# A change to a kernel

A Trainium2 kernel in raw Bass. Each change is traced through the code before it is run; then its result is given, and at the end why.

## The inputs

From the reference program:

~~~python
kernel_name = 'mk_lm_tower_d1_tok_ids1024_r4_f59bf0'
~~~

The reference program's inputs, by name, type and shape:

~~~text
x: int32 [16, 128]
L0_tok_base_weight: float32 [256, 8000]
L0_tok_lora_A: float32 [8000, 16]
L0_tok_lora_B: float32 [16, 256]
L0_attn_Wq: float32 [256, 256]
L0_attn_Wk: float32 [256, 256]
L0_attn_Wv: float32 [256, 512]
L0_attn_Wg: float32 [256, 512]
L0_attn_gk_w1: float32 [256, 16]
L0_attn_gk_w2: float32 [16, 256]
L0_attn_gk_b2: float32 [256]
L0_attn_g_norm_w: float32 [128]
L0_attn_Wo: float32 [512, 256]
L0_ffn_w1: float32 [8, 256, 704]
L0_ffn_w3: float32 [8, 256, 704]
L0_ffn_w2: float32 [8, 704, 256]
~~~

## The kernel

This version passes the check below. Parts that the changes do not touch are left out, as marked.

~~~python
import concourse.bass as bass
from concourse import mybir
from contextlib import ExitStack
B, S, D = 16, 128, 256
VOCAB, RANK = 8000, 16
H, DV, CHUNK = 4, 128, 64
DK = D // H
NV = H * DV
GATE_NORM, EPS = 16.0, 1e-5
E, F = 8, 704
P = 128
KT = D // P
TW = D + RANK
NP = B // 2
PT = 2 * S
FC = -(-F // P)
FT = F - (FC - 1) * P
POS = S // E
ET = B * POS
WCOLS = RANK + 2 * D + 2 * NV
C13 = KT * 2 * P
T13 = KT * 2 * FT
W13 = (FC - 1) * C13 + T13
RAW = W13 + FC * D
TABLE_LN_EXP, TABLE_SILU = 6, 18
def need(eng, sem, count):
    if isinstance(count, int) and count <= 0:
        return
    eng.wait_ge(sem, count)
def wait_apart(eng, sem, count, passed):
    need(eng, sem, count)
    eng.sem_inc(passed, 1)
def least(count, top):
    return min(count, top) if isinstance(count, int) else count
def layer_kernel(nc, ids, table, w_attn, w_o, lora_b, w2_bias, g_norm, w13, w2_main, w2_tail,
                 scratch, out):
    f32, f32r, i32 = mybir.dt.float32, mybir.dt.float32r, mybir.dt.int32
    ALU, ACT, AX = mybir.AluOpType, mybir.ActivationFunctionType, mybir.AxisListType
    ctx = ExitStack()
    with ctx:
        def sb(name, shape, dt=f32):
            return ctx.enter_context(nc.sbuf_tensor(name, shape, dt))
        def sem(name):
            return ctx.enter_context(nc.semaphore(name))
# ... lines 45 to 48 left out
        loraB_sb = sb("loraB_sb", [RANK, D])
        w2b_sb = sb("w2b_sb", [RANK + 1, D])
        gn_sb = sb("gn_sb", [P, 1])
        wa_hi = sb("wa_hi", [P, KT, WCOLS], f32r)
# ... lines 53 to 55 left out
        raw = [sb(f"raw{s}", [P, RAW]) for s in range(2)]
        e_hi = sb("e_hi", [P, RAW], f32r)
        e_lo = sb("e_lo", [P, RAW], f32r)
# ... lines 59 to 62 left out
        G = sb("G", [P, 2, TW])
        Hres = sb("Hres", [P, B, D])
# ... lines 65 to 69 left out
        mv2 = sb("mv2", [P, 2, 2])
        veps2 = sb("veps2", [P, 2])
        rstd2 = sb("rstd2", [P, 2])
# ... lines 73 to 75 left out
        loraT = sb("loraT", [RANK, PT])
        xgT = sb("xgT", [RANK + 1, PT])
# ... lines 78 to 93 left out
        xn2 = sb("xn2", [P, 2, D])
# ... lines 95 to 101 left out
        bank = [ctx.enter_context(nc.psum_tensor(f"bank{n}", [P, 512], f32)) for n in range(8)]
# ... lines 103 to 107 left out
        v_ps = bank[5]
        small_ps = bank[6]
        lora_ps = wo_ps = bank[7]
        g_ps = [bank[7], bank[6]]
        gu_ps = [bank[0], bank[1], bank[2]]
        y_ps = [bank[3], bank[4]]
        ids_in, ids_done, consts, gates_in, wa_in, wo_in, gn_in = map(
            sem, ["ids_in", "ids_done", "consts", "gates_in", "wa_in", "wo_in", "gn_in"])
        ids_sel = sem("ids_sel")
        gathered = [sem(f"gathered{t}") for t in range(2)]
        wa_hi_done, wa_lo_done, ones_done = sem("wa_hi_done"), sem("wa_lo_done"), sem("ones_done")
        lt_done, lt_copied, lora_done, h_done = sem("lt_done"), sem("lt_copied"), sem("lora_done"), sem("h_done")
        bn_done, mv_done, veps_done, rstd_done, xn_done = (
            sem("bn_done"), sem("mv_done"), sem("veps_done"), sem("rstd_done"), sem("xn_done"))
        xt_done, xhi_done, xlo_done = sem("xt_done"), sem("xhi_done"), sem("xlo_done")
        xg_done, xg_copied, z_done = sem("xg_done"), sem("xg_copied"), sem("z_done")
# ... lines 124 to 126 left out
        v_done, v_copied, g_done, silu_done = sem("v_done"), sem("v_copied"), sem("g_done"), sem("silu_done")
# ... lines 128 to 130 left out
        wo_done, h2_done, h2_stored = sem("wo_done"), sem("h2_done"), sem("h2_stored")
        bn2_done, mv2_done, veps2_done, rstd2_done, xn2_done = (
            sem("bn2_done"), sem("mv2_done"), sem("veps2_done"), sem("rstd2_done"), sem("xn2_done"))
        xt2_done, x2hi_done, x2lo_done = sem("xt2_done"), sem("x2hi_done"), sem("x2lo_done")
        raw_in = [sem(f"raw_in{s}") for s in range(2)]
        w13_hi_done, w13_lo_done = sem("w13_hi_done"), sem("w13_lo_done")
        w2_hi_done, w2_lo_done = sem("w2_hi_done"), sem("w2_lo_done")
# ... lines 138 to 144 left out
        def steps(eng, step):
            for i in (-1, 0, 1):
                step(i)
            with eng.Fori(2, NP - 1) as i:
                step(i)
            for i in (NP - 1, NP, NP + 1):
                step(i)
        def on(j):
            return not isinstance(j, int) or 0 <= j < NP
        def experts(eng, expert):
            expert(0, 0)
            expert(1, 1)
            with eng.Fori(1, E // 2) as pair:
                for s in range(2):
                    expert(pair * 2 + s, s)
        def chunk13(c):
            return (c * C13, C13 if c < FC - 1 else T13)
        def chunk2(c):
            return (W13 + c * D, D)
        def rows2(c):
            return P if c < FC - 1 else FT
        def raw_count(e, s):
            return (e // 2 + 1) * 48 if isinstance(e, int) else (e - s) * 24 + 48
        def x2_view(x2, j):
            return x2[:, :].rearrange("p (e kt i j) -> p kt e i j", e=E, kt=2 * KT, i=POS)[:, :, :, :, bass.ds(j, 1)].rearrange(
                "p kt e i j -> p kt e (i j)")
        def xt2_src():
            return xt2_ps[:, :].rearrange("p (kt e i) -> p kt e i", kt=2 * KT, e=E)
        @block.sync
        def _(sp):
            sp.dma_start(ids_raw[:, :], ids).then_inc(ids_in, 16)
            sp.dma_start(raw[1][:, 0:KT * WCOLS].rearrange("p (k n) -> p k n", k=KT),
                         w_attn.rearrange("(k p) n -> p k n", p=P)).then_inc(wa_in, 16)
            sp.dma_start(loraB_sb[:, :], lora_b).then_inc(gates_in, 16)
            sp.dma_start(w2b_sb[:, :], w2_bias).then_inc(gates_in, 16)
            sp.dma_start(gn_sb[:, :], g_norm).then_inc(gn_in, 16)
            sp.dma_start(raw[1][:, KT * WCOLS:KT * WCOLS + H * D].rearrange("p (h n) -> p h n", h=H),
                         w_o.rearrange("(h p) n -> p h n", p=P)).then_inc(wo_in, 16)
            def load_expert(e, s):
                sp.dma_start(raw[s][:, 0:W13], w13[e, :, :]).then_inc(raw_in[s], 16)
                sp.dma_start(raw[s][:, W13:W13 + (FC - 1) * D], w2_main[e, :, :]).then_inc(raw_in[s], 16)
                sp.dma_start(raw[s][0:FT, W13 + (FC - 1) * D:RAW], w2_tail[e, :, :]).then_inc(raw_in[s], 16)
            load_expert(0, 0)
            sp.wait_ge(wa_lo_done, 3)
            load_expert(1, 1)
            def store_h2(j):
                sp.wait_ge(h2_done, j + 1)
                sp.dma_start(scratch[:, :, bass.ds(j, 1), :].rearrange("t p j d -> p t (j d)"),
                             Hres[:, bass.ds(j * 2, 2), :]).then_inc(h2_stored, 16)
            with sp.Fori(0, NP) as j:
                store_h2(j)
            sp.wait_ge(h2_stored, 16 * NP)
            def load_residual(e, s):
                sp.dma_start(h_res[:, s, :].rearrange("p (t d) -> p t d", t=2),
                             scratch[:, bass.ds(e * POS, POS), :, :].rearrange("t i j d -> (i j) t d")
                             ).then_inc(res_in[s], 16)
            def store_out(e, s):
                sp.wait_ge(y_done, e + 1)
                sp.dma_start(out[e, :, :] if isinstance(e, int) else
                             out[bass.ds(e, 1), :, :].rearrange("e p n -> p (e n)"),
                             y_out[:, s, :]).then_inc(stored[s], 16)
            sp.wait_ge(x2lo_done, NP)
            load_residual(0, 0)
            load_residual(1, 1)
            def expert(e, s, last=False):
                if not last:
                    sp.wait_ge(w13_lo_done, (e + 1) * FC)
                    sp.wait_ge(w2_lo_done, (e + 1) * FC)
                    if isinstance(e, int):
                        load_expert(e + 2, s)
                    else:
                        sp.dma_start(raw[s][:, 0:W13], w13[bass.ds(e + 2, 1), :, :].rearrange("e p n -> p (e n)")).then_inc(raw_in[s], 16)
                        sp.dma_start(raw[s][:, W13:W13 + (FC - 1) * D], w2_main[bass.ds(e + 2, 1), :, :].rearrange("e p n -> p (e n)")).then_inc(raw_in[s], 16)
                        sp.dma_start(raw[s][0:FT, W13 + (FC - 1) * D:RAW], w2_tail[bass.ds(e + 2, 1), :, :].rearrange("e p n -> p (e n)")).then_inc(raw_in[s], 16)
                store_out(e, s)
                if not last:
                    load_residual(e + 2, s)
            with sp.Fori(0, E // 2 - 1) as pair:
                for s in range(2):
                    expert(pair * 2 + s, s)
            for s in range(2):
                expert(E - 2 + s, s, last=True)
            for s in range(2):
                sp.wait_ge(stored[s], 16 * (E // 2))
        @block.gpsimd
        def _(pool):
            def select(n, tile, op, fill, base, step, channel):
                pool.wait_ge(consts, n)
                nc.gpsimd.affine_select(out=tile, in_=tile, compare_op=op, fill=fill, base=base,
                                        pattern=[[step, P]], channel_multiplier=channel).then_inc(consts, 1)
            select(5, ident[:, :], ALU.not_equal, 1.0, 0, -1, 1)
            select(6, mask[:, :], ALU.is_ge, 0.0, 0, 1, -1)
            select(7, cum_w[0:CHUNK, :], ALU.is_ge, -1.0 / GATE_NORM, 0, 1, -1)
            select(8, cum_w[CHUNK:P, :], ALU.is_ge, 0.0, -CHUNK, 1, -1)
            pool.wait_ge(consts, 9)
            pool.wait_ge(ids_done, 3)
            def gather(j):
                if on(j):
                    for t in range(2):
                        need(pool, gathered[t], 16 * j)
                    nc.gpsimd.tensor_copy(ids_now[:, :], ids_ok[:, bass.ds(j * 2, 2)]).then_inc(ids_sel, 1)
                    need(pool, h_done, j)
                    need(pool, lt_done, j)
                    wait_apart(pool, ids_sel, j + 1, pool_passed)
                    for t in range(2):
                        nc.gpsimd.indirect_dma_start(
                            G[:, t, :], None, table,
                            bass.IndirectOffsetOnAxis(ap=ids_now[:, t:t + 1], axis=0)).then_inc(gathered[t], 16)
            def split_first(c):
                a, n = chunk13(c)
                pool.wait_ge(w13_hi_done, c + 1)
                nc.gpsimd.tensor_tensor(e_lo[:, a:a + n], raw[0][:, a:a + n],
                                        e_hi[:, a:a + n].bitcast(f32), ALU.subtract).then_inc(w13_lo_done, 1)
            def step(i):
                if on(i - 2):
                    j = i - 2
                    need(pool, rstd2_done, j)
                    wait_apart(pool, mv2_done, j + 1, pool_passed)
                    nc.gpsimd.tensor_scalar(veps2[:, :], mv2[:, :, 1], 1.0, EPS, ALU.mult, ALU.add).then_inc(veps2_done, 1)
                    pool.wait_ge(veps2_done, j + 1)
                    need(pool, xn2_done, j)
                    nc.gpsimd.tensor_tensor(rstd2[:, :], veps2[:, :], minus_half[:, 0:2], ALU.pow).then_inc(rstd2_done, 1)
                if on(i + 1):
                    j = i + 1
                    need(pool, rstd_done, j)
                    wait_apart(pool, mv_done, j + 1, pool_passed)
                    nc.gpsimd.tensor_scalar(veps[:, :], mv[:, :, 1], 1.0, EPS, ALU.mult, ALU.add).then_inc(veps_done, 1)
                    pool.wait_ge(veps_done, j + 1)
                    need(pool, xn_done, j)
                    nc.gpsimd.tensor_tensor(rstd[:, :], veps[:, :], minus_half[:, 0:2], ALU.pow).then_inc(rstd_done, 1)
                    gather(j + 1)
                if on(i - 1):
                    j = i - 1
                    for t in range(2):
                        need(pool, rr_done, 2 * j + t - 1)
                        wait_apart(pool, ss_done, 2 * j + t + 1, pool_passed)
                        nc.gpsimd.tensor_scalar(ms[:, t, :], ss[:, t, :], 1.0 / DV, EPS, ALU.mult, ALU.add).then_inc(ms_done, 1)
                        pool.wait_ge(ms_done, 2 * j + t + 1)
                        need(pool, og_done, 2 * j + t - 1)
                        nc.gpsimd.tensor_tensor(rr[:, t, :], ms[:, t, :], minus_half[:, 0:H], ALU.pow).then_inc(rr_done, 1)
            gather(0)
            for i in (-1, 0, 1):
                step(i)
            for c in range(FC):
                split_first(c)
            with pool.Fori(2, NP - 2) as i:
                step(i)
            for i in (NP - 2, NP - 1, NP, NP + 1):
                step(i)
            def expert(e, s):
                for c in range(FC):
                    a, n = chunk13(c)
                    pool.wait_ge(w13_hi_done, (e + 1) * FC + c + 1)
                    nc.gpsimd.tensor_tensor(e_lo[:, a:a + n], raw[1 - s][:, a:a + n],
                                            e_hi[:, a:a + n].bitcast(f32), ALU.subtract).then_inc(w13_lo_done, 1)
            with pool.Fori(0, E // 2 - 1) as pair:
                for s in range(2):
# ... lines 302 to 304 left out
        def _(act):
            def copy(dst, src):
                return nc.scalar.activation(dst, src, ACT.Copy)
            def table_set(n):
                act.add_instruction(mybir.InstLoadActFuncSet(
                    name=nc.get_next_instruction_name(), engine=mybir.EngineType.Activation, act_func_set_id=n))
            table_set(TABLE_LN_EXP)
            wa_raw = raw[1][:, 0:KT * WCOLS].rearrange("p (k n) -> p k n", k=KT)
            act.wait_ge(wa_in, 16)
            copy(wa_hi[:, :, 0:RANK + 2 * D], wa_raw[:, :, 0:RANK + 2 * D]).then_inc(wa_hi_done, 1)
            def step(i):
                en, fw, bk, cc = i + 1, i, i - 1, i - 2
                if on(fw):
                    j = fw
                    act.wait_ge(xt_done, j + 1)
                    need(act, v_done, 2 * j)
                    copy(x_hi[:, :, :].rearrange("p k n -> p (k n)"), xt_ps[:, :]).then_inc(xhi_done, 1)
                if on(en):
                    j = en
                    act.wait_ge(lt_done, j + 1)
                    need(act, lora_done, j)
                    copy(loraT[:, :], small_ps[0:RANK, 0:PT]).then_inc(lt_copied, 1)
                if isinstance(i, int) and i == -1:
                    copy(wa_hi[:, :, RANK + 2 * D:], wa_raw[:, :, RANK + 2 * D:]).then_inc(wa_hi_done, 1)
                if on(fw):
                    j = fw
                    act.wait_ge(xg_done, j + 1)
                    act.wait_ge(ones_done, 1)
                    need(act, z_done, j)
                    copy(xgT[0:RANK, :], small_ps[0:RANK, PT:2 * PT]).then_inc(xg_copied, 1)
                def square(t):
                    j = bk
                    act.wait_ge(pv_done, 2 * j + t + 1)
                    need(act, ss_done, 2 * j + t)
                    nc.scalar.activation(sq[:, :], o_ps[t][:, :], ACT.Square).then_inc(sq_done, 1)
                def o_high(t):
                    j = bk
                    act.wait_ge(ot_done, 2 * j + t + 1)
                    need(act, wo_done, j)
                    copy(o_hi[:, t, :, :].rearrange("p h n -> p (h n)"), o_ps[t][:, :]).then_inc(ohi_done, 1)
                def v_copy(t):
                    j = fw
                    act.wait_ge(v_done, 2 * j + t + 1)
                    need(act, pv_done, 2 * j + t - 1)
                    copy(v_sb[:, t, :], v_ps[:, :]).then_inc(v_copied, 1)
                def silu(t):
                    j = fw
                    act.wait_ge(g_done, 2 * j + t + 1)
                    need(act, og_done, 2 * j + t - 1)
                    nc.scalar.activation(sg[:, t, :], g_ps[t][:, :], ACT.Silu).then_inc(silu_done, 1)
                if on(bk):
                    square(0)
                if on(cc):
                    j = cc
                    act.wait_ge(xt2_done, j + 1)
                    copy(x2_view(x2_hi, j), xt2_src()).then_inc(x2hi_done, 1)
                if on(fw):
                    j = fw
# ... lines 363 to 386 left out
                if on(bk):
                    o_high(1)
                if on(fw):
                    table_set(TABLE_LN_EXP)
            for i in (-1, 0, 1):
                step(i)
            act.wait_ge(raw_in[0], 48)
            for c in range(FC):
                a, n = chunk13(c)
                copy(e_hi[:, a:a + n], raw[0][:, a:a + n]).then_inc(w13_hi_done, 1)
                a, n = chunk2(c)
                copy(e_hi[0:rows2(c), a:a + n], raw[0][0:rows2(c), a:a + n]).then_inc(w2_hi_done, 1)
            with act.Fori(2, NP - 1) as i:
                step(i)
            for i in (NP - 1, NP, NP + 1):
                step(i)
            table_set(TABLE_SILU)
            def w13_high(e, s, c):
                a, n = chunk13(c)
                if c == 0:
                    act.wait_ge(raw_in[1 - s], raw_count(e + 1, 1 - s))
                act.wait_ge(up_done, e * FC + c + 1)
                copy(e_hi[:, a:a + n], raw[1 - s][:, a:a + n]).then_inc(w13_hi_done, 1)
            def w2_high(e, s, c):
                a, n = chunk2(c)
                act.wait_ge(down_done, e * FC + c + 1)
                copy(e_hi[0:rows2(c), a:a + n], raw[1 - s][0:rows2(c), a:a + n]).then_inc(w2_hi_done, 1)
            def expert(e, s, before=True, after=True):
                for c in range(FC):
                    n = e * FC + c
# ... lines 417 to 435 left out
        def _(dve):
            nc.vector.memset(ident[:, :], 0.0).then_inc(consts, 1)
            nc.vector.memset(mask[:, :], float(DK) ** -0.5).then_inc(consts, 1)
            nc.vector.memset(cum_w[0:CHUNK, :], 0.0).then_inc(consts, 1)
            nc.vector.memset(cum_w[CHUNK:P, :], 1.0 / GATE_NORM).then_inc(consts, 1)
            nc.vector.memset(minus_half[:, :], -0.5).then_inc(consts, 1)
            nc.vector.memset(xgT[:, :], 1.0).then_inc(ones_done, 1)
            dve.wait_ge(ids_in, 16)
            nc.vector.tensor_scalar(ids_f[:, :], ids_raw[:, :], 0.0, float(VOCAB), ALU.is_lt, ALU.mult).then_inc(ids_done, 1)
            dve.wait_ge(ids_done, 1)
            nc.vector.tensor_tensor(ids_f[:, :], ids_raw[:, :], ids_f[:, :], ALU.add).then_inc(ids_done, 1)
            dve.wait_ge(ids_done, 2)
            nc.vector.tensor_scalar(ids_ok[:, :], ids_f[:, :], 0.0, float(VOCAB - 1), ALU.max, ALU.min).then_inc(ids_done, 1)
            wa_raw = raw[1][:, 0:KT * WCOLS].rearrange("p (k n) -> p k n", k=KT)
            wo_raw = raw[1][:, KT * WCOLS:KT * WCOLS + H * D]
            wo_hi2 = wo_hi[:, :, :].rearrange("p h n -> p (h n)")
            wo_lo2 = wo_lo[:, :, :].rearrange("p h n -> p (h n)")
            wo_scaled, wo_hi_done = sem("wo_scaled"), sem("wo_hi_done")
            def wa_low(part, cols):
                dve.wait_ge(wa_hi_done, part)
                nc.vector.tensor_tensor(wa_lo[:, :, cols], wa_raw[:, :, cols],
                                        wa_hi[:, :, cols].bitcast(f32), ALU.subtract).then_inc(wa_lo_done, 1)
            wa_low(1, slice(0, RANK + 2 * D))
            def norm(src, j, stats, mv, bn_done, mv_done, rstd_done, xn_done):
                for t in range(2):
                    last = nc.vector.bn_stats(stats[:, t, :], src[:, bass.ds(2 * j + t, 1), :].rearrange("p o d -> p (o d)"))
                last.then_inc(bn_done, 1)
                need(dve, rstd_done, j)
                need(dve, xn_done, j)
                wait_apart(dve, bn_done, j + 1, dve_passed)
                for t in range(2):
                    last = nc.vector.bn_aggr(mv[:, t, :], stats[:, t, :])
                last.then_inc(mv_done, 1)
            def normed(dst, src, j, mv, rstd, xn_done):
                for t in range(2):
                    last = nc.vector.tensor_scalar(
                        dst[:, t, :], src[:, bass.ds(2 * j + t, 1), :].rearrange("p o d -> p (o d)"),
                        mv[:, t, 0:1], rstd[:, t:t + 1], ALU.subtract, ALU.mult)
                last.then_inc(xn_done, 1)
            def step(i):
                en, fw, bk, cc = i + 1, i, i - 1, i - 2
                if on(fw):
                    dve.wait_ge(xhi_done, fw + 1)
                    nc.vector.tensor_tensor(x_lo[:, :, :].rearrange("p k n -> p (k n)"), xt_ps[:, :],
                                            x_hi[:, :, :].rearrange("p k n -> p (k n)").bitcast(f32),
                                            ALU.subtract).then_inc(xlo_done, 1)
                if on(bk):
                    j = bk
                    dve.wait_ge(a_done, j + 1)
                    dve.wait_ge(consts, 9)
                    need(dve, pv_done, 2 * j)
                    for r in range(2):
                        nc.vector.tensor_tensor(
# ... lines 489 to 491 left out
                if on(cc):
                    j = cc
                    dve.wait_ge(wo_done, j + 1)
                    rows = Hres[:, bass.ds(2 * j, 2), :]
                    nc.vector.tensor_tensor(rows, rows, wo_ps[:, :].rearrange("p (t d) -> p t d", t=2), ALU.add).then_inc(h2_done, 1)
                    need(dve, mv2_done, j)
                    wait_apart(dve, h2_done, j + 1, dve_passed)
                    norm(Hres, j, stats2, mv2, bn2_done, mv2_done, rstd2_done, xn2_done)
                if on(en):
                    j = en
                    dve.wait_ge(lora_done, j + 1)
                    for t in range(2):
                        dve.wait_ge(gathered[t], 16 * j + 16)
                    nc.vector.tensor_tensor(Hres[:, bass.ds(2 * j, 2), :], G[:, :, 0:D],
                                            lora_ps[:, :].rearrange("p (t d) -> p t d", t=2), ALU.add).then_inc(h_done, 1)
                    need(dve, mv_done, j)
                    wait_apart(dve, h_done, j + 1, dve_passed)
                    norm(Hres, j, stats, mv, bn_done, mv_done, rstd_done, xn_done)
                if isinstance(i, int) and i == -1:
                    wa_low(2, slice(RANK + 2 * D, WCOLS))
                if on(cc):
                    j = cc
                    dve.wait_ge(rstd2_done, j + 1)
                    need(dve, xt2_done, j)
                    normed(xn2, Hres, j, mv2, rstd2, xn2_done)
                if on(en):
                    j = en
                    dve.wait_ge(rstd_done, j + 1)
                    need(dve, xt_done, j)
                    normed(xn, Hres, j, mv, rstd, xn_done)
                if isinstance(i, int) and i == -1:
                    dve.wait_ge(wo_in, 16)
                    dve.wait_ge(gn_in, 16)
                    nc.vector.tensor_scalar(wo_raw, wo_raw, gn_sb[:, 0:1], None, ALU.mult).then_inc(wo_scaled, 1)
                    dve.wait_ge(wo_scaled, 1)
                    nc.vector.tensor_copy(wo_hi2, wo_raw).then_inc(wo_hi_done, 1)
                    dve.wait_ge(wo_hi_done, 1)
                    nc.vector.tensor_tensor(wo_lo2, wo_raw, wo_hi2.bitcast(f32), ALU.subtract).then_inc(wa_lo_done, 1)
                def sums(t):
                    j = bk
                    dve.wait_ge(sq_done, 2 * j + t + 1)
                    need(dve, ms_done, 2 * j + t - 1)
                    nc.vector.tensor_reduce(ss[:, t, :], sq[:, :].rearrange("p (h n) -> p h n", h=H), AX.X,
                                            ALU.add).then_inc(ss_done, 1)
                def gated(t):
                    j = bk
                    dve.wait_ge(rr_done, 2 * j + t + 1)
                    dve.wait_ge(silu_done, 2 * j + t + 1)
                    need(dve, ot_done, 2 * j + t - 1)
                    for h in range(H):
                        cols = slice(h * DV, (h + 1) * DV)
                        last = nc.vector.scalar_tensor_tensor(og[:, t, cols], o_ps[t][:, cols], rr[:, t, h:h + 1],
                                                              sg[:, t, cols], ALU.mult, ALU.mult)
                    last.then_inc(og_done, 1)
                def o_low(t):
                    j = bk
                    dve.wait_ge(ohi_done, 2 * j + t + 1)
                    nc.vector.tensor_tensor(o_lo[:, t, :, :].rearrange("p h n -> p (h n)"), o_ps[t][:, :],
                                            o_hi[:, t, :, :].rearrange("p h n -> p (h n)").bitcast(f32),
                                            ALU.subtract).then_inc(olo_done, 1)
                if on(bk):
                    sums(0)
                if on(cc):
                    j = cc
                    dve.wait_ge(x2hi_done, j + 1)
                    nc.vector.tensor_tensor(x2_view(x2_lo, j), xt2_src(), x2_view(x2_hi, j).bitcast(f32),
                                            ALU.subtract).then_inc(x2lo_done, 1)
                if on(fw):
                    j = fw
                    dve.wait_ge(ln_done, j + 1)
                    need(dve, cum_done, j)
                    nc.vector.scalar_tensor_tensor(gk[:, :, :].rearrange("p a b -> p (a b)"), z_ps[:, :], 0.0,
                                                   lsig[:, :], ALU.min, ALU.subtract).then_inc(gk_done, 1)
                if on(bk):
                    gated(0)
# ... lines 567 to 578 left out
                    nc.vector.tensor_tensor(kg[:, :, :].rearrange("p k n -> p (k n)"), k_ps[:, :],
                                            e_neg[:, :, :].rearrange("p k n -> p (k n)"), ALU.mult).then_inc(kg_done, 1)
                if on(bk):
                    o_low(1)
            for i in (-1, 0, 1):
                step(i)
            for c in range(FC):
                a, n = chunk2(c)
                r = rows2(c)
                dve.wait_ge(w2_hi_done, c + 1)
                nc.vector.tensor_tensor(e_lo[0:r, a:a + n], raw[0][0:r, a:a + n], e_hi[0:r, a:a + n].bitcast(f32),
                                        ALU.subtract).then_inc(w2_lo_done, 1)
            with dve.Fori(2, NP - 1) as i:
                step(i)
            for i in (NP - 1, NP, NP + 1):
                step(i)
            def w2_low(e, s, c):
                a, n = chunk2(c)
                r = rows2(c)
                dve.wait_ge(w2_hi_done, (e + 1) * FC + c + 1)
                nc.vector.tensor_tensor(e_lo[0:r, a:a + n], raw[1 - s][0:r, a:a + n],
                                        e_hi[0:r, a:a + n].bitcast(f32), ALU.subtract).then_inc(w2_lo_done, 1)
            def result(e, s):
                dve.wait_ge(down_done, (e + 1) * FC)
                dve.wait_ge(res_in[s], (e // 2 + 1) * 16 if isinstance(e, int) else (e - s) * 8 + 16)
                need(dve, stored[s], (e // 2) * 16 if isinstance(e, int) else (e - s) * 8)
                for t in range(2):
                    last = nc.vector.tensor_tensor(y_out[:, s, t * D:(t + 1) * D], y_ps[t][:, 0:D],
                                                   h_res[:, s, t * D:(t + 1) * D], ALU.add)
                last.then_inc(y_done, 1)
            def expert(e, s, before=True, after=True):
                for c in range(FC):
                    n = e * FC + c
# ... lines 612 to 623 left out
                    nc.vector.tensor_tensor(h_lo[0:r, w:w + ET], h32[0:r, w:w + ET],
                                            h_hi[0:r, w:w + ET].bitcast(f32), ALU.subtract).then_inc(hlo_done, 1)
                    if c >= 2 and after:
                        w2_low(e, s, c - 2)
# ... lines 628 to 638 left out
        def _(pe):
            mm = nc.tensor.matmul
            def split_mm(out, w_pairs, x_pairs):
                n = len(w_pairs)
                for k, ((wh, wl), (xh, xl)) in enumerate(zip(w_pairs, x_pairs)):
                    mm(out, wh, xh, start=k == 0, stop=False)
                    mm(out, wh, xl, start=False, stop=False)
                    last = mm(out, wl, xh, start=False, stop=k == n - 1)
                return last
            COL_Q, COL_K, COL_G, COL_V = RANK, RANK + D, RANK + 2 * D, RANK + 2 * D + NV
            def weights(c0, n):
                return [(wa_hi[:, k, c0:c0 + n], wa_lo[:, k, c0:c0 + n]) for k in range(KT)]
            def tokens(c0, n):
                return [(x_hi[:, k, c0:c0 + n], x_lo[:, k, c0:c0 + n]) for k in range(KT)]
            pe.wait_ge(consts, 9)
            pe.wait_ge(gates_in, 32)
            def step(i):
                en, fw, bk, cc = i + 1, i, i - 1, i - 2
# ... lines 657 to 671 left out
                            for r in range(2):
                                rows = slice(r * DK, (r + 1) * DK)
                                cols = slice((t * 2 + m) * P, (t * 2 + m + 1) * P)
                                last = mm(a_ps[r][:, cols], kg[rows, m, t * S:(t + 1) * S],
                                          qg[rows, m, t * S:(t + 1) * S], start=True, stop=True)
                    last.then_inc(a_done, 1)
                if on(en):
                    j = en
                    for t in range(2):
                        pe.wait_ge(gathered[t], 16 * j + 16)
                    need(pe, silu_done, 2 * (j - 1))
                    for t in range(2):
                        last = nc.tensor.transpose(small_ps[0:RANK, t * S:(t + 1) * S], G[:, t, D:TW], ident[:, :])
                    last.then_inc(lt_done, 1)
                if on(cc):
                    j = cc
                    if isinstance(j, int) and j == 0:
                        pe.wait_ge(wa_lo_done, 3)
                    need(pe, silu_done, least(2 * j + 3, 2 * NP))
                    for t in range(2):
                        pe.wait_ge(olo_done, 2 * j + t + 1)
                        last = split_mm(wo_ps[:, t * D:(t + 1) * D],
                                        [(o_hi[:, t, h, :], o_lo[:, t, h, :]) for h in range(H)],
                                        [(wo_hi[:, h, :], wo_lo[:, h, :]) for h in range(H)])
                    last.then_inc(wo_done, 1)
                if on(en):
                    j = en
                    pe.wait_ge(lt_copied, j + 1)
                    need(pe, h2_done, j - 2)
                    for t in range(2):
                        last = mm(lora_ps[:, t * D:(t + 1) * D], loraT[:, t * S:(t + 1) * S], loraB_sb[:, :],
                                  start=True, stop=True)
                    last.then_inc(lora_done, 1)
                if on(fw):
                    j = fw
                    pe.wait_ge(xlo_done, j + 1)
                    if isinstance(j, int) and j == 0:
                        pe.wait_ge(wa_lo_done, 1)
                    need(pe, silu_done, 2 * j)
                    split_mm(small_ps[0:RANK, PT:2 * PT], weights(0, RANK), tokens(0, PT)).then_inc(xg_done, 1)
                    need(pe, qg_done, j)
                    for m in range(KT):
                        last = split_mm(q_ps[:, m * PT:(m + 1) * PT], weights(COL_Q + m * P, P), tokens(0, PT))
                    last.then_inc(q_done, 1)
                    need(pe, kg_done, j)
                    for m in range(KT):
                        last = split_mm(k_ps[:, m * PT:(m + 1) * PT], weights(COL_K + m * P, P), tokens(0, PT))
                    last.then_inc(k_done, 1)
                def values(t):
                    j = bk
                    pe.wait_ge(am_done, 2 * j + 2)
                    if t == 0:
                        need(pe, xlo_done, least(j + 2, NP))
                        need(pe, olo_done, 2 * j - 1)
                    else:
                        need(pe, x2lo_done, j)
                        need(pe, olo_done, 2 * j)
                    for h in range(H):
                        last = mm(o_ps[t][:, h * DV:(h + 1) * DV], am[:, h % 2, t, h // 2, :],
                                  v_sb[:, t, h * DV:(h + 1) * DV], start=True, stop=True)
                    last.then_inc(pv_done, 1)
                def output_gate(t):
                    j = fw
                    if isinstance(j, int) and j == 0:
                        pe.wait_ge(wa_lo_done, 2)
                    if t == 0:
                        need(pe, h_done, least(j + 2, NP))
                        need(pe, h2_done, j - 1)
                    else:
                        pe.wait_ge(xg_copied, j + 1)
                        need(pe, lt_copied, least(j + 2, NP))
                    split_mm(g_ps[t][:, :], tokens(t * S, S), weights(COL_G, NV)).then_inc(g_done, 1)
                def v_proj(t):
                    j = fw
                    if t == 0:
                        need(pe, am_done, 2 * j)
                    else:
                        pe.wait_ge(v_copied, 2 * j + 1)
                    split_mm(v_ps[:, :], tokens(t * S, S), weights(COL_V, NV)).then_inc(v_done, 1)
                def o_transpose(t):
                    j = bk
                    pe.wait_ge(og_done, 2 * j + t + 1)
                    for h in range(H):
                        last = nc.tensor.transpose(o_ps[t][:, h * P:(h + 1) * P], og[:, t, h * DV:(h + 1) * DV], ident[:, :])
                    last.then_inc(ot_done, 1)
                if on(bk):
                    values(0)
                if on(cc):
                    j = cc
                    pe.wait_ge(xn2_done, j + 1)
                    pe.wait_ge(olo_done, 2 * j + 2)
                    for t in range(2):
                        for k in range(KT):
                            last = nc.tensor.transpose(xt2_ps[:, k * PT + t * S:k * PT + (t + 1) * S],
                                                       xn2[:, t, k * P:(k + 1) * P], ident[:, :])
                    last.then_inc(xt2_done, 1)
                if on(fw):
                    j = fw
# ... lines 770 to 828 left out
            def expert(e, s, before=True):
                for c in range(FC):
                    up(e, c)
                    if c >= 2:
                        down(e, c - 2)
                    elif before:
                        down(e - 1, FC - 2 + c)
# ... lines 836 to 842 left out
def kernel(x, L0_tok_base_weight, L0_tok_lora_A, L0_tok_lora_B, L0_attn_Wq, L0_attn_Wk, L0_attn_Wv,
# ... lines 844 to 848 left out
    def a(v):
        return np.asarray(v)
    def chunks(w):
        w = a(w).reshape(E, KT, P, F)
        full = w[:, :, :, :(FC - 1) * P].reshape(E, KT, P, FC - 1, P).transpose(0, 2, 3, 1, 4)
        return full, w[:, :, :, (FC - 1) * P:].transpose(0, 2, 1, 3)
# ... lines 855 to 871 left out
    args = [nc.dram_tensor(k, v.shape, mybir.dt.from_np(v.dtype), kind="ExternalInput").ap() for k, v in arrays.items()]
    scratch = nc.dram_tensor("scratch", [2, S, B // 2, D], mybir.dt.float32, kind="Internal").ap()
    out = nc.dram_tensor("out", [E, P, 2 * D], mybir.dt.float32, kind="ExternalOutput").ap()
# ... lines 875 to 879 left out
~~~

## The check

Each version is built for the chip and then run in the instruction-level simulator with its race detector on. The run must end, and the outputs must be finite and agree with the reference within bounds. A version can fail by a data race, a semaphore race, a deadlock, NaN or inf, wrong values, a read of memory that it has not written, or a refusal by the build. The simulator fills memory that was never written with NaN and refuses most reads of bytes that still belong to an earlier tile.

## Change 1, to the kernel above

~~~diff
--- before.py
+++ after.py
@@ -18,6 +18,7 @@
 POS = S // E
 ET = B * POS
 WCOLS = RANK + 2 * D + 2 * NV
+WQK = RANK + 2 * D
 C13 = KT * 2 * P
 T13 = KT * 2 * FT
 W13 = (FC - 1) * C13 + T13
@@ -111,8 +112,8 @@
         g_ps = [bank[7], bank[6]]
         gu_ps = [bank[0], bank[1], bank[2]]
         y_ps = [bank[3], bank[4]]
-        ids_in, ids_done, consts, gates_in, wa_in, wo_in, gn_in = map(
-            sem, ["ids_in", "ids_done", "consts", "gates_in", "wa_in", "wo_in", "gn_in"])
+        ids_in, ids_done, consts, gates_in, wa_in, wa_rest_in, wo_in, gn_in = map(
+            sem, ["ids_in", "ids_done", "consts", "gates_in", "wa_in", "wa_rest_in", "wo_in", "gn_in"])
         ids_sel = sem("ids_sel")
         gathered = [sem(f"gathered{t}") for t in range(2)]
         wa_hi_done, wa_lo_done, ones_done = sem("wa_hi_done"), sem("wa_lo_done"), sem("ones_done")
@@ -163,6 +164,14 @@
             return (W13 + c * D, D)
         def rows2(c):
             return P if c < FC - 1 else FT
+        def first_chunk(i):
+            return not isinstance(i, int) or 0 <= i - 2 < FC
+        def first13(c):
+            a, n = chunk13(c) if isinstance(c, int) else (c * C13, C13)
+            return slice(a, a + n) if isinstance(c, int) else bass.ds(a, n)
+        def first2(c):
+            rows = slice(0, rows2(c) if isinstance(c, int) else P)
+            return rows, slice(W13 + c * D, W13 + (c + 1) * D) if isinstance(c, int) else bass.ds(c * D + W13, D)
         def raw_count(e, s):
             return (e // 2 + 1) * 48 if isinstance(e, int) else (e - s) * 24 + 48
         def x2_view(x2, j):
@@ -173,11 +182,15 @@
         @block.sync
         def _(sp):
             sp.dma_start(ids_raw[:, :], ids).then_inc(ids_in, 16)
-            sp.dma_start(raw[1][:, 0:KT * WCOLS].rearrange("p (k n) -> p k n", k=KT),
-                         w_attn.rearrange("(k p) n -> p k n", p=P)).then_inc(wa_in, 16)
+            wa_raw = raw[1][:, 0:KT * WCOLS].rearrange("p (k n) -> p k n", k=KT)
+            wa_dram = w_attn.rearrange("(k p) n -> p k n", p=P)
+            sp.dma_start(wa_raw[:, :, 0:WQK], wa_dram[:, :, 0:WQK]).then_inc(wa_in, 16)
             sp.dma_start(loraB_sb[:, :], lora_b).then_inc(gates_in, 16)
             sp.dma_start(w2b_sb[:, :], w2_bias).then_inc(gates_in, 16)
             sp.dma_start(gn_sb[:, :], g_norm).then_inc(gn_in, 16)
+            for t in range(2):
+                sp.wait_ge(gathered[t], 16)
+            sp.dma_start(wa_raw[:, :, WQK:WCOLS], wa_dram[:, :, WQK:WCOLS]).then_inc(wa_rest_in, 16)
             sp.dma_start(raw[1][:, KT * WCOLS:KT * WCOLS + H * D].rearrange("p (h n) -> p h n", h=H),
                          w_o.rearrange("(h p) n -> p h n", p=P)).then_inc(wo_in, 16)
             def load_expert(e, s):
@@ -251,10 +264,10 @@
                             G[:, t, :], None, table,
                             bass.IndirectOffsetOnAxis(ap=ids_now[:, t:t + 1], axis=0)).then_inc(gathered[t], 16)
             def split_first(c):
-                a, n = chunk13(c)
+                cols = first13(c)
                 pool.wait_ge(w13_hi_done, c + 1)
-                nc.gpsimd.tensor_tensor(e_lo[:, a:a + n], raw[0][:, a:a + n],
-                                        e_hi[:, a:a + n].bitcast(f32), ALU.subtract).then_inc(w13_lo_done, 1)
+                nc.gpsimd.tensor_tensor(e_lo[:, cols], raw[0][:, cols],
+                                        e_hi[:, cols].bitcast(f32), ALU.subtract).then_inc(w13_lo_done, 1)
             def step(i):
                 if on(i - 2):
                     j = i - 2
@@ -266,13 +279,17 @@
                     nc.gpsimd.tensor_tensor(rstd2[:, :], veps2[:, :], minus_half[:, 0:2], ALU.pow).then_inc(rstd2_done, 1)
                 if on(i + 1):
                     j = i + 1
+                    late = isinstance(i, int) and i == -1
+                    if not late:
+                        gather(j + 1)
                     need(pool, rstd_done, j)
                     wait_apart(pool, mv_done, j + 1, pool_passed)
                     nc.gpsimd.tensor_scalar(veps[:, :], mv[:, :, 1], 1.0, EPS, ALU.mult, ALU.add).then_inc(veps_done, 1)
                     pool.wait_ge(veps_done, j + 1)
                     need(pool, xn_done, j)
                     nc.gpsimd.tensor_tensor(rstd[:, :], veps[:, :], minus_half[:, 0:2], ALU.pow).then_inc(rstd_done, 1)
-                    gather(j + 1)
+                    if late:
+                        gather(j + 1)
                 if on(i - 1):
                     j = i - 1
                     for t in range(2):
@@ -282,11 +299,11 @@
                         pool.wait_ge(ms_done, 2 * j + t + 1)
                         need(pool, og_done, 2 * j + t - 1)
                         nc.gpsimd.tensor_tensor(rr[:, t, :], ms[:, t, :], minus_half[:, 0:H], ALU.pow).then_inc(rr_done, 1)
+                if first_chunk(i):
+                    split_first(i - 2)
             gather(0)
             for i in (-1, 0, 1):
                 step(i)
-            for c in range(FC):
-                split_first(c)
             with pool.Fori(2, NP - 2) as i:
                 step(i)
             for i in (NP - 2, NP - 1, NP, NP + 1):
@@ -311,7 +328,7 @@
             table_set(TABLE_LN_EXP)
             wa_raw = raw[1][:, 0:KT * WCOLS].rearrange("p (k n) -> p k n", k=KT)
             act.wait_ge(wa_in, 16)
-            copy(wa_hi[:, :, 0:RANK + 2 * D], wa_raw[:, :, 0:RANK + 2 * D]).then_inc(wa_hi_done, 1)
+            copy(wa_hi[:, :, 0:WQK], wa_raw[:, :, 0:WQK]).then_inc(wa_hi_done, 1)
             def step(i):
                 en, fw, bk, cc = i + 1, i, i - 1, i - 2
                 if on(fw):
@@ -319,19 +336,26 @@
                     act.wait_ge(xt_done, j + 1)
                     need(act, v_done, 2 * j)
                     copy(x_hi[:, :, :].rearrange("p k n -> p (k n)"), xt_ps[:, :]).then_inc(xhi_done, 1)
+                if isinstance(i, int) and i == 0:
+                    act.wait_ge(wa_rest_in, 16)
+                    copy(wa_hi[:, :, WQK:], wa_raw[:, :, WQK:]).then_inc(wa_hi_done, 1)
+                if on(fw):
+                    j = fw
+                    act.wait_ge(xg_done, j + 1)
+                    act.wait_ge(ones_done, 1)
+                    need(act, z_done, j)
+                    copy(xgT[0:RANK, :], small_ps[0:RANK, PT:2 * PT]).then_inc(xg_copied, 1)
                 if on(en):
                     j = en
                     act.wait_ge(lt_done, j + 1)
                     need(act, lora_done, j)
                     copy(loraT[:, :], small_ps[0:RANK, 0:PT]).then_inc(lt_copied, 1)
-                if isinstance(i, int) and i == -1:
-                    copy(wa_hi[:, :, RANK + 2 * D:], wa_raw[:, :, RANK + 2 * D:]).then_inc(wa_hi_done, 1)
-                if on(fw):
-                    j = fw
-                    act.wait_ge(xg_done, j + 1)
-                    act.wait_ge(ones_done, 1)
-                    need(act, z_done, j)
-                    copy(xgT[0:RANK, :], small_ps[0:RANK, PT:2 * PT]).then_inc(xg_copied, 1)
+                if first_chunk(i):
+                    c = i - 2
+                    act.wait_ge(raw_in[0], 48)
+                    copy(e_hi[:, first13(c)], raw[0][:, first13(c)]).then_inc(w13_hi_done, 1)
+                    rows, cols = first2(c)
+                    copy(e_hi[rows, cols], raw[0][rows, cols]).then_inc(w2_hi_done, 1)
                 def square(t):
                     j = bk
                     act.wait_ge(pv_done, 2 * j + t + 1)
@@ -390,12 +414,6 @@
                     table_set(TABLE_LN_EXP)
             for i in (-1, 0, 1):
                 step(i)
-            act.wait_ge(raw_in[0], 48)
-            for c in range(FC):
-                a, n = chunk13(c)
-                copy(e_hi[:, a:a + n], raw[0][:, a:a + n]).then_inc(w13_hi_done, 1)
-                a, n = chunk2(c)
-                copy(e_hi[0:rows2(c), a:a + n], raw[0][0:rows2(c), a:a + n]).then_inc(w2_hi_done, 1)
             with act.Fori(2, NP - 1) as i:
                 step(i)
             for i in (NP - 1, NP, NP + 1):
@@ -455,7 +473,7 @@
                 dve.wait_ge(wa_hi_done, part)
                 nc.vector.tensor_tensor(wa_lo[:, :, cols], wa_raw[:, :, cols],
                                         wa_hi[:, :, cols].bitcast(f32), ALU.subtract).then_inc(wa_lo_done, 1)
-            wa_low(1, slice(0, RANK + 2 * D))
+            wa_low(1, slice(0, WQK))
             def norm(src, j, stats, mv, bn_done, mv_done, rstd_done, xn_done):
                 for t in range(2):
                     last = nc.vector.bn_stats(stats[:, t, :], src[:, bass.ds(2 * j + t, 1), :].rearrange("p o d -> p (o d)"))
@@ -479,6 +497,8 @@
                     nc.vector.tensor_tensor(x_lo[:, :, :].rearrange("p k n -> p (k n)"), xt_ps[:, :],
                                             x_hi[:, :, :].rearrange("p k n -> p (k n)").bitcast(f32),
                                             ALU.subtract).then_inc(xlo_done, 1)
+                if isinstance(i, int) and i == 0:
+                    wa_low(2, slice(WQK, WCOLS))
                 if on(bk):
                     j = bk
                     dve.wait_ge(a_done, j + 1)
@@ -497,6 +517,9 @@
                     need(dve, mv2_done, j)
                     wait_apart(dve, h2_done, j + 1, dve_passed)
                     norm(Hres, j, stats2, mv2, bn2_done, mv2_done, rstd2_done, xn2_done)
+                    dve.wait_ge(rstd2_done, j + 1)
+                    need(dve, xt2_done, j)
+                    normed(xn2, Hres, j, mv2, rstd2, xn2_done)
                 if on(en):
                     j = en
                     dve.wait_ge(lora_done, j + 1)
@@ -507,19 +530,18 @@
                     need(dve, mv_done, j)
                     wait_apart(dve, h_done, j + 1, dve_passed)
                     norm(Hres, j, stats, mv, bn_done, mv_done, rstd_done, xn_done)
-                if isinstance(i, int) and i == -1:
-                    wa_low(2, slice(RANK + 2 * D, WCOLS))
-                if on(cc):
-                    j = cc
-                    dve.wait_ge(rstd2_done, j + 1)
-                    need(dve, xt2_done, j)
-                    normed(xn2, Hres, j, mv2, rstd2, xn2_done)
                 if on(en):
                     j = en
                     dve.wait_ge(rstd_done, j + 1)
                     need(dve, xt_done, j)
                     normed(xn, Hres, j, mv, rstd, xn_done)
-                if isinstance(i, int) and i == -1:
+                if first_chunk(i):
+                    c = i - 2
+                    rows, cols = first2(c)
+                    dve.wait_ge(w2_hi_done, c + 1)
+                    nc.vector.tensor_tensor(e_lo[rows, cols], raw[0][rows, cols], e_hi[rows, cols].bitcast(f32),
+                                            ALU.subtract).then_inc(w2_lo_done, 1)
+                if isinstance(i, int) and i == 0:
                     dve.wait_ge(wo_in, 16)
                     dve.wait_ge(gn_in, 16)
                     nc.vector.tensor_scalar(wo_raw, wo_raw, gn_sb[:, 0:1], None, ALU.mult).then_inc(wo_scaled, 1)
@@ -582,12 +604,6 @@
                     o_low(1)
             for i in (-1, 0, 1):
                 step(i)
-            for c in range(FC):
-                a, n = chunk2(c)
-                r = rows2(c)
-                dve.wait_ge(w2_hi_done, c + 1)
-                nc.vector.tensor_tensor(e_lo[0:r, a:a + n], raw[0][0:r, a:a + n], e_hi[0:r, a:a + n].bitcast(f32),
-                                        ALU.subtract).then_inc(w2_lo_done, 1)
             with dve.Fori(2, NP - 1) as i:
                 step(i)
             for i in (NP - 1, NP, NP + 1):
@@ -675,7 +691,7 @@
                                 last = mm(a_ps[r][:, cols], kg[rows, m, t * S:(t + 1) * S],
                                           qg[rows, m, t * S:(t + 1) * S], start=True, stop=True)
                     last.then_inc(a_done, 1)
-                if on(en):
+                def lora_transpose():
                     j = en
                     for t in range(2):
                         pe.wait_ge(gathered[t], 16 * j + 16)
@@ -683,6 +699,14 @@
                     for t in range(2):
                         last = nc.tensor.transpose(small_ps[0:RANK, t * S:(t + 1) * S], G[:, t, D:TW], ident[:, :])
                     last.then_inc(lt_done, 1)
+                def lora():
+                    j = en
+                    pe.wait_ge(lt_copied, j + 1)
+                    need(pe, h2_done, j - 2)
+                    for t in range(2):
+                        last = mm(lora_ps[:, t * D:(t + 1) * D], loraT[:, t * S:(t + 1) * S], loraB_sb[:, :],
+                                  start=True, stop=True)
+                    last.then_inc(lora_done, 1)
                 if on(cc):
                     j = cc
                     if isinstance(j, int) and j == 0:
@@ -694,14 +718,6 @@
                                         [(o_hi[:, t, h, :], o_lo[:, t, h, :]) for h in range(H)],
                                         [(wo_hi[:, h, :], wo_lo[:, h, :]) for h in range(H)])
                     last.then_inc(wo_done, 1)
-                if on(en):
-                    j = en
-                    pe.wait_ge(lt_copied, j + 1)
-                    need(pe, h2_done, j - 2)
-                    for t in range(2):
-                        last = mm(lora_ps[:, t * D:(t + 1) * D], loraT[:, t * S:(t + 1) * S], loraB_sb[:, :],
-                                  start=True, stop=True)
-                    last.then_inc(lora_done, 1)
                 if on(fw):
                     j = fw
                     pe.wait_ge(xlo_done, j + 1)
@@ -709,14 +725,28 @@
                         pe.wait_ge(wa_lo_done, 1)
                     need(pe, silu_done, 2 * j)
                     split_mm(small_ps[0:RANK, PT:2 * PT], weights(0, RANK), tokens(0, PT)).then_inc(xg_done, 1)
+                late = isinstance(i, int) and i == 0
+                if on(en) and not late:
+                    lora_transpose()
+                if on(fw):
+                    j = fw
                     need(pe, qg_done, j)
                     for m in range(KT):
                         last = split_mm(q_ps[:, m * PT:(m + 1) * PT], weights(COL_Q + m * P, P), tokens(0, PT))
                     last.then_inc(q_done, 1)
+                if on(en):
+                    if late:
+                        lora_transpose()
+                    else:
+                        lora()
+                if on(fw):
+                    j = fw
                     need(pe, kg_done, j)
                     for m in range(KT):
                         last = split_mm(k_ps[:, m * PT:(m + 1) * PT], weights(COL_K + m * P, P), tokens(0, PT))
                     last.then_inc(k_done, 1)
+                if on(en) and late:
+                    lora()
                 def values(t):
                     j = bk
                     pe.wait_ge(am_done, 2 * j + 2)
~~~

### Trace

1. The diff, hunk by hunk.
- `WQK` = 16 + 512 = 528; new semaphore `wa_rest_in`.
- `first_chunk`, `first13`, `first2`: chunk indices into `raw[0]`, `e_hi`, `e_lo`.
- SP: the `w_attn` load splits at column 528; the rest, `w_o` and expert 0 now follow `gathered[t]` ≥ 16.
- Pool: `split_first` moves into `step`; `gather(j + 1)` moves ahead of the `rstd` block except at i = −1.
- ACT: the second `wa_hi` copy moves to i = 0; the `xgT` copy now precedes the `loraT` copy (both bank 6); expert-0 copies move into `step`.
- DVE: `wa_low(2, …)` and the `wo` split move to i = 0; `normed(xn2, …)` moves up; the `w2` low split moves into `step`.
- PE: `lora_transpose` (bank 6) follows the `xg` matmul; `lora` (bank 7) follows q, or k at i = 0.

2. Chunk indices. FC = 6, FT = 704 − 640 = 64, NP = 8, C13 = 512, T13 = 256, W13 = 2816. Chunk c = i − 2 runs over i = 2..7. ACT and DVE loop over 2..6 (c = 0..4, full chunks) and take c = 5 at integer i = 7: columns 2560:2816, and rows 0:64 of columns 4096:4352, the bytes of the `w2_tail` load. Pool loops over 2..5 and takes c = 4, 5 as integers. Steps 8 and 9 give c = 6, 7, off. Each of the four semaphores still reaches 6. `raw[0]` is covered by `act.wait_ge(raw_in[0], 48)`, and the low parts wait for `c + 1`.

3. SP at start. `gather(0)` needs `consts` 9 and `ids_done` 3 only, and SP issues the `ids` load before its new wait. `gathered[t]` passes 16 again only after Pool's own `need(pool, gathered[t], 16 * j)`. The `wa_hi[:, :, WQK:]` copy has `wa_rest_in`. `wa_lo_done` still counts 1 (before the steps), 2 (`wa_low(2)`), 3 (`wo_lo2`), so PE's waits on 1, 2, 3 keep their meaning. ACT reaches the copy after `xt_done` 1 and before `xg_done`; neither depends on it. No cycle there.

4. Pool order against DVE. Pool step i: `rstd2` (i − 2), then `gather(i + 2)`, which needs `h_done` ≥ i + 2 and `lt_done` ≥ i + 2. DVE step i does the cc block, waits `rstd2_done` ≥ i − 1 (Pool's first block, needing `mv2_done` just raised and `xn2_done` of the step before), then raises `h_done` to i + 2 in the en block. Pool then gathers and computes `rstd`, which DVE waits for next. For i = 2: `rstd2_done` 1, `h_done` 4, `rstd_done` 4. The chain is acyclic, and `G` stays guarded by both of its readers' semaphores.

5. Bank 7: `wo_ps`, `lora_ps`, `g_ps[0]`. PE step i writes wo (cc), lora (en), gate 0. `lora` needs `h2_done` ≥ j − 2 = i − 1, the DVE read of `wo_ps` in step i. Gate 0 needs `h_done` ≥ i + 2, the read of `lora_ps`. Did silu(0) of step i − 1 finish before lora? It raises `silu_done` to 2i − 1; `lora_transpose`, earlier on PE in both orders, needs 2(j − 1) = 2i. Bank 7 is closed.

6. Bank 6, old order. PE: transpose into `small_ps[0:16, 0:256]`, then `pe.wait_ge(lt_copied, j + 1)` in lora, then the `xg` matmul into `small_ps[0:16, 256:512]`. ACT read `loraT`, then waited `xg_done` and read `xgT`. So the `lt_copied` wait sat between ACT's first read and PE's second write, and PE wrote nothing more to bank 6 until gate 1, behind `xg_copied`. No PE write could overlap an ACT read of this bank.

7. Bank 6, new order, i = 1 (fw = 1, en = 2, not late). PE runs `split_mm(small_ps[0:RANK, PT:2 * PT], …).then_inc(xg_done, 1)`, giving 2, then `lora_transpose()`. Its waits are `gathered[t]` ≥ 48 and `silu_done` ≥ 2. The second was already met by `need(pe, silu_done, 2 * j)` before the matmul. `gather(2)` was issued in Pool step 0 and waits on nothing from ACT step 1. ACT meanwhile does `act.wait_ge(xg_done, 2)` and reads `small_ps[0:RANK, PT:2 * PT]`. Does anything order the transposes' write of columns 0:256 against that read? PE's only printed `xg_copied` wait is in `output_gate(1)`, later in the step. ACT's read waits `xg_done`, `ones_done`, `z_done`, none raised after the transpose; `lt_done` is waited only after the `xgT` copy. ACT's read is released by the completion of the `xg` matmul, while the transposes only follow that matmul in PE's program order.

8. The bytes are disjoint, but both lie in bank 6, partitions 0–15, quadrant 0. The Trainium skill, "PSUM — Partial Sum Buffer", states that two engines on one bank and quadrant collide even at disjoint columns, and that guarding must go by bank and quadrant. The write and read are an unordered pair, a bank conflict. The same holds for i = 2..6 (i = 6: `xg_done` 7, en = 7). At i = 7 en is off.

9. Earlier trips. At i = −1 fw is off, so only the transpose writes bank 6, and ACT reads after `lt_done` 1. The `xg` matmul of i = 0 follows lora's `lt_copied` ≥ 1 wait from step −1. At i = 0 (`late`) the q matmuls stand between `xg` and the transpose. They add `need(pe, qg_done, 0)`, which is empty. That gives time but no semaphore, and ACT may be held at `wa_rest_in` and the large `wa_hi` copy before its `xgT` read. The pair is unordered already at i = 0.

10. Remaining places. Gate 1 keeps `xg_copied` ≥ j + 1 and `lt_copied` ≥ j + 2, so its write to bank 6 is safe. `loraT` overwrite keeps `need(act, lora_done, j)`. ACT's chain xg → `xgT` copy → `lt_done` → `loraT` copy → lora has no backward wait. ACT reaches c in step c + 2 before `square(0)`, and Pool's `split_first` ends its step, so `w13_hi_done` arrives in time. SP's `load_expert(0, 0)` precedes its wait on `wa_lo_done` 3. Parts of `step`, `expert` and `down` are left out; the left-out PE lines of `step` stand before the `xg` matmul or after `values(0)`, not between it and the transpose.

11. Weighing. Indices, counts and bank 7 close, and no deadlock shows in the printed lines. One fault remains: the `pe.wait_ge(lt_copied, …)` separation on bank 6 is gone, and PE's transpose into `small_ps[0:16, 0:256]` is unordered with ACT's read of `small_ps[0:16, 256:512]` on every trip from i = 0 to 6. The ordering is missing on every schedule. The forecast is a PSUM bank conflict reported as a data race, first at i = 0 or i = 1.

Verdict before the run: it fails with a data race (chance of passing: 14 in 100).

### Result

The version failed with a data race.

~~~text
PsumBankConflict: PSUM bank conflict (core 0): PE WRITE(bank6) and the earlier Activation READ(bank6) both use PSUM bank 6, partitions 0-31, and nothing orders them: the earlier instruction is Activation instruction #5 and engine PE is only synchronized with Activation instructions through #3.
Prior Instruction I-530 : ACT Activation wait:S[ones_done]>=1 out=[dt.float32@xgT_set:[[256, 16], [1, 256]]] in=[dt.float32@bank6_set+256:[[512, 16], [1, 256]], 0, 1, 0] func=ActivationFunctionType.Copy  update:S[xg_copied]++1
Current Instruction I-1953 :  PE Matmult wait:S[gathered1]>=32 out=[dt.float32@bank6_set:[[512, 16], [1, 128]]] in=[dt.float32@ident_set:[[128, 128], [1, 128]], dt.float32@G_set+256:[[544, 128], [1, 16]]] start_tensor_calc=True stop_tensor_calc=True is_transpose=True tile_size=(128, 32) tile_position=(0, 0) 
~~~

## Trying a fix

Step 9 found it: `gathered1` >= 32 on I-1953 means en = 1, hence i = 0; I-530 is ACT's `xgT` read of bank 6, raising `xg_copied` to 1. The moved `lora_transpose` needs that count, `xg_copied` >= j, which covers i = 0 to 6.

~~~diff
--- before.py
+++ after.py
@@ -697,4 +697,5 @@
                         pe.wait_ge(gathered[t], 16 * j + 16)
                     need(pe, silu_done, 2 * (j - 1))
+                    need(pe, xg_copied, j)
                     for t in range(2):
                         last = nc.tensor.transpose(small_ps[0:RANK, t * S:(t + 1) * S], G[:, t, D:TW], ident[:, :])
~~~

In step i, j = i + 1, and ACT's `xgT` copy raises `xg_copied` to i + 1, so the transposes follow that read; at i = -1 the wait is empty. The new risk is a deadlock, but the copy needs only `xg_done`, `ones_done`, `z_done` of the previous trip and, at i = 0, `wa_rest_in`, none raised after the transposes. Left-out lines could still hide a second conflict. Chance of passing: 87 in 100.

The patched version passed the check.

The run bears out the cure: the added `need(pe, xg_copied, j)` removes the reported conflict, and the feared deadlock or second conflict did not show in the simulator; the patched version was not run on a chip. It gives up the overlap of the `loraT` transposes with the `xgT` copy, and at i = 1 to 6 also holds the q matmuls behind that copy. The new orders stay, and the printed code shows nowhere else to mend.

## Why change 1 failed

Two engines on one PSUM bank and quadrant collide even at disjoint columns, by the Trainium skill, "PSUM — Partial Sum Buffer". A chip would be harmed if they overlap: error 1004 and mostly wrong reads. Before the change the transposes preceded the `xg` matmul on PE, so `xg_done` put ACT's `xgT` read after them, and `pe.wait_ge(lt_copied, j + 1)` kept the matmul off the `loraT` read.

The trace in hindsight. Steps 7 and 8 found the missing `xg_copied` wait and the bank and quadrant rule; step 9 named the reported pair, at i = 0, which settles "first at i = 0 or i = 1".

Step 3 holds in "ACT reaches the copy after `xt_done` 1 and before `xg_done`; neither depends on it": the `xg` matmul waits `xlo_done` 1 and `wa_lo_done` 1, and DVE raises both before `wa_low(2)`, which waits for that copy. The patched version leans on this, since its transposes now wait for ACT's `xgT` copy behind it.

Step 10 placed the left-out PE lines from the omission marks; the message confirms that at i = 0 no wait there orders the pair.

To carry over. When a change reorders accesses of two engines to one PSUM bank and quadrant, even at different columns, check that semaphores order each access after the other engine's preceding one, directly or through a chain of waits. Run the first trip by hand, since `need` drops counts of 0 or less.
